# DLRM tower: regroup work rebalanced between ScalarE and VectorE, with the next block's table splits interleaved among the regroups

A Trainium2 kernel in raw Bass, reviewed for correctness before it was run.

## The reference

~~~python
import numpy as np
import jax
import jax.numpy as jnp
def _softmax(x, axis=-1):
    return jax.nn.softmax(x, axis=axis)
def _gelu(x):
    return jax.nn.gelu(x, approximate=True)
def _silu(x):
    return jax.nn.silu(x)
def _sigmoid(x):
    return jax.nn.sigmoid(x)
def _layernorm(x, axis=-1, eps=1e-05):
    m = jnp.mean(x, axis=axis, keepdims=True)
    v = jnp.var(x, axis=axis, keepdims=True)
    return (x - m) / jnp.sqrt(v + eps)
def _scatter_add(tgt, idx, src, axis=0):
    return tgt.at[idx].add(src)
def _segment_sum(src, seg, n):
    return jax.ops.segment_sum(src, seg, n)
kernel_name = 'mk_dlrm_tower_d1_rec_r8_e3bb91'
def setup_inputs(seed: int=0):
    np.random.seed(seed)
    _w = jnp.asarray
    def _rec_inputs():
        import jax
        import jax.numpy as jnp
        _tk = jax.random.key(seed)
        ids = jnp.stack([jax.random.randint(jax.random.fold_in(_tk, 200 + f), (2048,), 0, v, jnp.int32) for f, v in enumerate([125000, 12500, 12500, 1000, 1000, 12500, 1250, 12500, 12500, 1000, 1250, 12500, 12500, 1000, 1000, 12500, 1250, 1000, 1250, 12500, 1000, 1000, 1000, 1000, 1000, 1000])], axis=1)
        tbl_0 = 0.05 * jax.random.normal(jax.random.fold_in(_tk, 500 + 0), (125000, 128), jnp.float32)
        tbl_1 = 0.05 * jax.random.normal(jax.random.fold_in(_tk, 500 + 1), (12500, 128), jnp.float32)
        tbl_2 = 0.05 * jax.random.normal(jax.random.fold_in(_tk, 500 + 2), (12500, 128), jnp.float32)
        tbl_3 = 0.05 * jax.random.normal(jax.random.fold_in(_tk, 500 + 3), (1000, 128), jnp.float32)
        tbl_4 = 0.05 * jax.random.normal(jax.random.fold_in(_tk, 500 + 4), (1000, 128), jnp.float32)
        tbl_5 = 0.05 * jax.random.normal(jax.random.fold_in(_tk, 500 + 5), (12500, 128), jnp.float32)
        tbl_6 = 0.05 * jax.random.normal(jax.random.fold_in(_tk, 500 + 6), (1250, 128), jnp.float32)
        tbl_7 = 0.05 * jax.random.normal(jax.random.fold_in(_tk, 500 + 7), (12500, 128), jnp.float32)
        tbl_8 = 0.05 * jax.random.normal(jax.random.fold_in(_tk, 500 + 8), (12500, 128), jnp.float32)
        tbl_9 = 0.05 * jax.random.normal(jax.random.fold_in(_tk, 500 + 9), (1000, 128), jnp.float32)
        tbl_10 = 0.05 * jax.random.normal(jax.random.fold_in(_tk, 500 + 10), (1250, 128), jnp.float32)
        tbl_11 = 0.05 * jax.random.normal(jax.random.fold_in(_tk, 500 + 11), (12500, 128), jnp.float32)
        tbl_12 = 0.05 * jax.random.normal(jax.random.fold_in(_tk, 500 + 12), (12500, 128), jnp.float32)
        tbl_13 = 0.05 * jax.random.normal(jax.random.fold_in(_tk, 500 + 13), (1000, 128), jnp.float32)
        tbl_14 = 0.05 * jax.random.normal(jax.random.fold_in(_tk, 500 + 14), (1000, 128), jnp.float32)
        tbl_15 = 0.05 * jax.random.normal(jax.random.fold_in(_tk, 500 + 15), (12500, 128), jnp.float32)
        tbl_16 = 0.05 * jax.random.normal(jax.random.fold_in(_tk, 500 + 16), (1250, 128), jnp.float32)
        tbl_17 = 0.05 * jax.random.normal(jax.random.fold_in(_tk, 500 + 17), (1000, 128), jnp.float32)
        tbl_18 = 0.05 * jax.random.normal(jax.random.fold_in(_tk, 500 + 18), (1250, 128), jnp.float32)
        tbl_19 = 0.05 * jax.random.normal(jax.random.fold_in(_tk, 500 + 19), (12500, 128), jnp.float32)
        tbl_20 = 0.05 * jax.random.normal(jax.random.fold_in(_tk, 500 + 20), (1000, 128), jnp.float32)
        tbl_21 = 0.05 * jax.random.normal(jax.random.fold_in(_tk, 500 + 21), (1000, 128), jnp.float32)
        tbl_22 = 0.05 * jax.random.normal(jax.random.fold_in(_tk, 500 + 22), (1000, 128), jnp.float32)
        tbl_23 = 0.05 * jax.random.normal(jax.random.fold_in(_tk, 500 + 23), (1000, 128), jnp.float32)
        tbl_24 = 0.05 * jax.random.normal(jax.random.fold_in(_tk, 500 + 24), (1000, 128), jnp.float32)
        tbl_25 = 0.05 * jax.random.normal(jax.random.fold_in(_tk, 500 + 25), (1000, 128), jnp.float32)
        _rk = jax.random.fold_in(_tk, 7)
        r_bottom_output = -0.000520686 + 1.00062 * jax.random.normal(jax.random.fold_in(_rk, 101), (2048, 128), jnp.float32)
        W_top1 = 0.0456912 * jax.random.normal(jax.random.fold_in(_tk, 801), (479, 512), jnp.float32)
        W_top2 = 0.0441942 * jax.random.normal(jax.random.fold_in(_tk, 802), (512, 256), jnp.float32)
        W_top3 = 0.0625 * jax.random.normal(jax.random.fold_in(_tk, 803), (256, 1), jnp.float32)
        b_top1 = jnp.zeros((512,), jnp.float32)
        b_top2 = jnp.zeros((256,), jnp.float32)
        return (r_bottom_output, ids, tbl_0, tbl_1, tbl_2, tbl_3, tbl_4, tbl_5, tbl_6, tbl_7, tbl_8, tbl_9, tbl_10, tbl_11, tbl_12, tbl_13, tbl_14, tbl_15, tbl_16, tbl_17, tbl_18, tbl_19, tbl_20, tbl_21, tbl_22, tbl_23, tbl_24, tbl_25, W_top1, b_top1, W_top2, b_top2, W_top3)
    r_bottom_output, ids, tbl_0, tbl_1, tbl_2, tbl_3, tbl_4, tbl_5, tbl_6, tbl_7, tbl_8, tbl_9, tbl_10, tbl_11, tbl_12, tbl_13, tbl_14, tbl_15, tbl_16, tbl_17, tbl_18, tbl_19, tbl_20, tbl_21, tbl_22, tbl_23, tbl_24, tbl_25, W_top1, b_top1, W_top2, b_top2, W_top3 = _rec_inputs()
    def _L0_rec_setup():
        import jax, jax.numpy as jnp
        import numpy as np
        NUM_FEATURES = 27
        _TRIU_I, _TRIU_J = np.triu_indices(NUM_FEATURES, k=1)
        key = jax.random.key(seed)
        k1, k2 = jax.random.split(key)
        bottom_output = jax.random.normal(k1, (2048, 128), dtype=jnp.float32)
        embeddings = jax.random.normal(k2, (2048, 26, 128), dtype=jnp.float32)
        return {'bottom_output': bottom_output, 'embeddings': embeddings}
    _L0_rec_all = _L0_rec_setup()
    _L0_rec_in = {k: v for k, v in _L0_rec_all.items() if k in ()}
    del _L0_rec_all
    return {'r_bottom_output': r_bottom_output, 'ids': ids, 'tbl_0': tbl_0, 'tbl_1': tbl_1, 'tbl_2': tbl_2, 'tbl_3': tbl_3, 'tbl_4': tbl_4, 'tbl_5': tbl_5, 'tbl_6': tbl_6, 'tbl_7': tbl_7, 'tbl_8': tbl_8, 'tbl_9': tbl_9, 'tbl_10': tbl_10, 'tbl_11': tbl_11, 'tbl_12': tbl_12, 'tbl_13': tbl_13, 'tbl_14': tbl_14, 'tbl_15': tbl_15, 'tbl_16': tbl_16, 'tbl_17': tbl_17, 'tbl_18': tbl_18, 'tbl_19': tbl_19, 'tbl_20': tbl_20, 'tbl_21': tbl_21, 'tbl_22': tbl_22, 'tbl_23': tbl_23, 'tbl_24': tbl_24, 'tbl_25': tbl_25, 'W_top1': W_top1, 'b_top1': b_top1, 'W_top2': W_top2, 'b_top2': b_top2, 'W_top3': W_top3}
def reference(r_bottom_output, ids, tbl_0, tbl_1, tbl_2, tbl_3, tbl_4, tbl_5, tbl_6, tbl_7, tbl_8, tbl_9, tbl_10, tbl_11, tbl_12, tbl_13, tbl_14, tbl_15, tbl_16, tbl_17, tbl_18, tbl_19, tbl_20, tbl_21, tbl_22, tbl_23, tbl_24, tbl_25, W_top1, b_top1, W_top2, b_top2, W_top3):
    import jax
    import jax.numpy as jnp
    def _L0_rec_ref(bottom_output, embeddings):
        import jax, jax.numpy as jnp
        import numpy as np
        NUM_FEATURES = 27
        _TRIU_I, _TRIU_J = np.triu_indices(NUM_FEATURES, k=1)
        all_emb = jnp.concatenate([bottom_output[:, None, :], embeddings], axis=1)
        gram = jnp.einsum('bfd,bgd->bfg', all_emb, all_emb)
        return gram[:, _TRIU_I, _TRIU_J]
    e = jnp.stack([tbl_0[ids[:, 0]], tbl_1[ids[:, 1]], tbl_2[ids[:, 2]], tbl_3[ids[:, 3]], tbl_4[ids[:, 4]], tbl_5[ids[:, 5]], tbl_6[ids[:, 6]], tbl_7[ids[:, 7]], tbl_8[ids[:, 8]], tbl_9[ids[:, 9]], tbl_10[ids[:, 10]], tbl_11[ids[:, 11]], tbl_12[ids[:, 12]], tbl_13[ids[:, 13]], tbl_14[ids[:, 14]], tbl_15[ids[:, 15]], tbl_16[ids[:, 16]], tbl_17[ids[:, 17]], tbl_18[ids[:, 18]], tbl_19[ids[:, 19]], tbl_20[ids[:, 20]], tbl_21[ids[:, 21]], tbl_22[ids[:, 22]], tbl_23[ids[:, 23]], tbl_24[ids[:, 24]], tbl_25[ids[:, 25]]], axis=1)
    z = _L0_rec_ref(r_bottom_output, e)
    z = z.reshape(z.shape[0], -1)
    h = jnp.concatenate([z, r_bottom_output], axis=1)
    h = jnp.maximum(h @ W_top1 + b_top1, 0.0)
    h = jnp.maximum(h @ W_top2 + b_top2, 0.0)
    y = h @ W_top3
    return y
_drawn_inputs = setup_inputs
def setup_inputs(seed=0):
    import zlib
    import numpy as np
    out = dict(_drawn_inputs(seed))
    spreads = {'b_top1': (0.0, 0.1), 'b_top2': (0.0, 0.1)}
    factors = {}
    for name, (base, spread) in spreads.items():
        noise = np.random.default_rng([zlib.crc32(name.encode()), seed]).standard_normal(out[name].shape)
        drawn = base * np.exp(spread * noise) if base else spread * noise
        out[name] = jnp.asarray(drawn.astype(out[name].dtype))
    for name, factor in factors.items():
        out[name] = (out[name] * factor).astype(out[name].dtype)
    return out
~~~

## The kernel before

This version passed the check below.

~~~python
from contextlib import ExitStack
import concourse.bass as bass
from concourse import mybir
P = 128
D = 128
BATCH = 2048
TABLES = 26
SLOTS = TABLES + 1
BLOCK_TILES = 4
BLOCKS = BATCH // (P * BLOCK_TILES)
TILES = BLOCKS * BLOCK_TILES
BLOCK = P * BLOCK_TILES
HIDDEN1, HIDDEN2 = 512, 256
M1, M2 = HIDDEN1 // P, HIDDEN2 // P
ONEHOT = [3, 4, 9, 13, 14, 17, 20]
ONEHOT_ROWS = 1000
CHUNKS = 8
ROW_PARTS = ONEHOT_ROWS // CHUNKS
NH = len(ONEHOT)
GATHERED = [f for f in range(TABLES) if f not in ONEHOT]
NG = len(GATHERED)
SLOT_TABLES = GATHERED + ONEHOT
GROUP = 4
GROUPS = -(-NG // GROUP)
SIZES = [min(GROUP, NG - GROUP * g) for g in range(GROUPS)]
BLOCK_GROUPS = BLOCK_TILES * GROUPS
RING = 2
QUADRANT = 32
GRAM = SLOTS - 1
TABLE_RING = 3
COLUMNS_FROM = [15, 19, 23, 11]
PAIR_TILES = 4
COLUMN_ROWS = [c + PAIR_TILES - 1 for c in COLUMNS_FROM]
ASIDE = 10
ASIDE_MOVES = [(7, 4, 10), (3, 4, 6), (1, 2, 2)]
FREE_ROW = QUADRANT * 3 + COLUMN_ROWS[3]
assert FREE_ROW + sum(n for _, _, n in ASIDE_MOVES) == P
K1 = PAIR_TILES + 1
F32 = mybir.dt.float32
F32R = mybir.dt.float32r
I32 = mybir.dt.int32
ALU = mybir.AluOpType
ACT = mybir.ActivationFunctionType
def dlrm_tower(nc, xT, ids, onehot_ids, row_numbers, gathered, onehot_tables, w1, b1, w2, b2, w3, out):
    with ExitStack() as ctx:
        def sb(name, shape, dt=F32):
            return ctx.enter_context(nc.sbuf_tensor(name, shape, dt))
        def psum(name, shape):
            return ctx.enter_context(nc.psum_tensor(name, shape, F32))
        def sem(name):
            return ctx.enter_context(nc.semaphore(name))
        identity = sb("identity", [P, P])
        index = [sb(f"index{h}", [P, 2 * NG], I32) for h in range(2)]
        rows = sb("rows", [P, RING, NG, D])
        features = sb("features", [P, BLOCK_TILES, P, SLOTS])
        bottom = sb("bottom", [P, BATCH])
        bottom_hi = sb("bottom_hi", [P, BLOCK], F32R)
        bottom_lo = sb("bottom_lo", [P, BLOCK], F32R)
        row_number = sb("row_number", [P, CHUNKS])
        table_raw = sb("table_raw", [P, 2, CHUNKS, D])
        table_hi = sb("table_hi", [P, TABLE_RING, CHUNKS, D], F32R)
        table_lo = sb("table_lo", [P, TABLE_RING, CHUNKS, D], F32R)
        wanted = sb("wanted", [P, 2, BLOCK], I32)
        pairs = sb("pairs", [P, 2, PAIR_TILES, P])
        aside = sb("aside", [P, 2, ASIDE, P])
        pairs_hi = sb("pairs_hi", [P, PAIR_TILES, BLOCK], F32R)
        pairs_lo = sb("pairs_lo", [P, PAIR_TILES, BLOCK], F32R)
        w1_hi = sb("w1_hi", [P, K1, HIDDEN1], F32R)
        w1_lo = sb("w1_lo", [P, K1, HIDDEN1], F32R)
        w2_hi = sb("w2_hi", [P, M1, HIDDEN2], F32R)
        w2_lo = sb("w2_lo", [P, M1, HIDDEN2], F32R)
        b1_sb = sb("b1_sb", [P, M1])
        b2_sb = sb("b2_sb", [P, M2])
        w3_sb = sb("w3_sb", [P, M2])
        h1 = sb("h1", [P, 2, BLOCK])
        h2 = sb("h2", [P, M2, BLOCK])
        y_sb = sb("y_sb", [1, BLOCK])
        onehot = sb("onehot", [P, CHUNKS, BLOCK], F32R)
        h1_hi = onehot[:, 0:M1]
        h1_lo = onehot[:, M1:2 * M1]
        w1_raw = aside[:].rearrange("p r c n -> p (r c n)").rearrange("p (k n) -> p k n", k=K1)
        w2_raw = h1[:].rearrange("p r n -> p (r n)").rearrange("p (k n) -> p k n", k=M1)
        turned = psum("turned", [P, 2, GROUP, P])
        gram = psum("gram", [P, 2, P // 4, QUADRANT])
        acc = psum("acc", [P, 2, BLOCK])
        index_landed = [sem(f"index_landed{h}") for h in range(2)]
        rows_landed = [[sem(f"rows_landed{r}_{g}") for g in range(GROUPS)] for r in range(RING)]
        bottom_landed = sem("bottom_landed")
        raw_landed = [sem(f"raw_landed{r}") for r in range(2)]
        wanted_landed = [sem(f"wanted_landed{r}") for r in range(2)]
        w1_landed = sem("w1_landed")
        w2_landed = sem("w2_landed")
        small_landed = sem("small_landed")
        row_number_landed = sem("row_number_landed")
        aside_landed = [sem(f"aside_landed{r}") for r in range(2)]
        out_landed = sem("out_landed")
        identity_zero = sem("identity_zero")
        identity_ready = sem("identity_ready")
        transposed = sem("transposed")
        grammed = sem("grammed")
        onehot_used = sem("onehot_used")
        accumulated = sem("accumulated")
        turned_out = sem("turned_out")
        act_regrouped = sem("act_regrouped")
        acc_out = sem("acc_out")
        table_high = sem("table_high")
        weights_high = sem("weights_high")
        dve_regrouped = sem("dve_regrouped")
        table_split = sem("table_split")
        onehot_ready = sem("onehot_ready")
        weights_split = sem("weights_split")
        cleared = sem("cleared")
        slot0_ready = sem("slot0_ready")
        bottom_high = sem("bottom_high")
        bottom_split = sem("bottom_split")
        pairs_high = sem("pairs_high")
        pairs_split = sem("pairs_split")
        h1_high = sem("h1_high")
        h1_split = sem("h1_split")
        gate = {name: sem(f"gate_{name}") for name in ("sp", "pool", "act", "dve")}
        PRIME_TRANSPOSED = RING * GROUPS
        PRIME_TURNED = 2
        PRIME_GRAMMED = BLOCK_TILES
        PRIME_REGROUPED = 2
        PRIME_PAIRS = 2
        PRIME_H1 = 2
        PRIME_OUT = 16
        MLP_FILLS = M1 + M2 + 1
        ACT_QUADRANTS = (0, 1, 2)
        DVE_QUADRANTS = (3,)
        def fills_before(b):
            return b * (NH + MLP_FILLS) + NH
        def fills_before_round(r):
            return 0 if isinstance(r, int) and r == 0 else fills_before(r - 1)
        def at_least(eng, semaphore, count):
            if not (isinstance(count, int) and count <= 0):
                eng.wait_ge(semaphore, count)
        def gated(eng, name, semaphore, count):
            at_least(eng, semaphore, count)
            if not isinstance(count, int):
                eng.sem_inc(gate[name], 1)
        def block_of(t, b):
            return t[:, bass.ds(b * BLOCK, BLOCK)]
        block = ctx.enter_context(nc.Block())
        @block.sync
        def _(sp):
            def load_raw(r, i):
                at_least(sp, table_split, r * NH + (i - 1 if i >= 2 else 0))
                sp.dma_start(table_raw[0:ROW_PARTS, i % 2], onehot_tables[i].rearrange("(p c) d -> p c d", c=CHUNKS)
                             ).then_inc(raw_landed[i % 2], 16)
            def load_wanted(r, i):
                gated(sp, "sp", onehot_ready, (r * NH + (i - 1 if i >= 2 else 0)) * CHUNKS)
                sp.dma_start(wanted[:, i % 2, :], onehot_ids[i:i + 1, bass.ds(r * BLOCK, BLOCK)].to_broadcast([P, BLOCK])
                             ).then_inc(wanted_landed[i % 2], 16)
            def load_index(b, h):
                for r in range(RING):
                    for g in range(GROUPS):
                        gated(sp, "sp", rows_landed[r][g], 16 * SIZES[g] * (2 * (b - 1) + h + 1))
                sp.dma_start(index[h][:], ids[bass.ds(b, 1), h].rearrange("o p i -> (o p) i")).then_inc(
                    index_landed[h], 16)
            def move_aside(b, q):
                sp.wait_ge(act_regrouped, b * BLOCK_TILES + q + 1 + PRIME_REGROUPED)
                sp.wait_ge(dve_regrouped, b * BLOCK_TILES + q + 1 + PRIME_REGROUPED)
                row = FREE_ROW
                for c, columns, n in ASIDE_MOVES:
                    sp.dma_start(pairs[row:row + n, q % 2, 0:columns, :],
                                 aside[0:n, q % 2, c - 1:c - 1 + columns, :]).then_inc(aside_landed[q % 2], 16)
                    row += n
            sp.dma_start(index[0][:], ids[0, 0]).then_inc(index_landed[0], 16)
            load_wanted(0, 0)
            sp.dma_start(row_number[:], row_numbers).then_inc(row_number_landed, 16)
            load_raw(0, 1)
            load_wanted(0, 1)
            sp.dma_start(index[1][:], ids[0, 1]).then_inc(index_landed[1], 16)
            for i in range(2, NH):
                load_raw(0, i)
                load_wanted(0, i)
                if i == 2:
                    sp.dma_start(bottom[:], xT).then_inc(bottom_landed, 16)
            sp.dma_start(w1_raw, w1).then_inc(w1_landed, 16)
            sp.dma_start(w2_raw, w2).then_inc(w2_landed, 16)
            for to, of in ((b1_sb, b1), (b2_sb, b2), (w3_sb, w3)):
                sp.dma_start(to[:], of).then_inc(small_landed, 16)
            with sp.Fori(0, BLOCKS - 1) as b:
                for i in range(2):
                    load_raw(b + 1, i)
                    load_wanted(b + 1, i)
                load_index(b + 1, 0)
                load_raw(b + 1, 2)
                load_raw(b + 1, 3)
                move_aside(b, 0)
                move_aside(b, 1)
                load_index(b + 1, 1)
                move_aside(b, 2)
                move_aside(b, 3)
                for i in range(2, NH):
                    load_wanted(b + 1, i)
                    if i + 2 < NH:
                        load_raw(b + 1, i + 2)
            for q in range(BLOCK_TILES):
                move_aside(BLOCKS - 1, q)
            sp.wait_ge(out_landed, 16 * BLOCKS + PRIME_OUT)
        @block.gpsimd
        def _(pool):
            pool.memset(identity[:], 0.0).then_inc(identity_zero, 1)
            pool.wait_ge(identity_zero, 1)
            pool.affine_select(out=identity[:], in_=identity[:], compare_op=ALU.not_equal, fill=1.0,
                               base=0, pattern=[[-1, P]], channel_multiplier=1).then_inc(identity_ready, 1)
            with pool.Fori(0, BLOCKS) as b:
                for q in range(BLOCK_TILES):
                    if q % 2 == 0:
                        pool.wait_ge(index_landed[q // 2], b * 16 + 16)
                    for g in range(GROUPS):
                        if g == 0:
                            gated(pool, "pool", transposed, b * BLOCK_GROUPS + q * GROUPS + 2)
                        if g == 2:
                            gated(pool, "pool", transposed, b * BLOCK_GROUPS + (q + 1) * GROUPS)
                        for f in range(GROUP * g, GROUP * g + SIZES[g]):
                            at = (q % 2) * NG + f
                            pool.indirect_dma_start(
                                out=rows[:, q % RING, f, :], out_offset=None, in_=gathered[f],
                                in_offset=bass.IndirectOffsetOnAxis(ap=index[q // 2][:, at:at + 1], axis=0),
                            ).then_inc(rows_landed[q % RING][g], 16)
        TURN_SAMPLES = 16
        TURN_TABLE = NH - GROUPS - 1
        @block.tensor
        def _(pe):
            pe.sem_inc(transposed, PRIME_TRANSPOSED)
            pe.sem_inc(grammed, PRIME_GRAMMED)
            def transpose_group(b, q, g):
                n = q * GROUPS + g
                pe.wait_ge(rows_landed[q % RING][g], 16 * SIZES[g] * (2 * b + q // 2 + 1))
                pe.wait_ge(turned_out, b * BLOCK_GROUPS + n - 1 + PRIME_TURNED)
                for i in range(SIZES[g]):
                    last = pe.transpose(turned[:, n % 2, i, :], rows[:, q % RING, GROUP * g + i, :], identity[:])
                last.then_inc(transposed, 1)
            def onehot_lookups(r, turn=None):
                for i in range(NH):
                    base = fills_before_round(r)
                    at_least(pe, acc_out, base if i == 0 else base + i - 1)
                    at_least(pe, table_split, r * NH + i + 1)
                    for c in range(CHUNKS):
                        at_least(pe, onehot_ready, (r * NH + i) * CHUNKS + c + 1)
                        pe.matmul(acc[:, i % 2, :], table_hi[0:ROW_PARTS, i % TABLE_RING, c, :], onehot[0:ROW_PARTS, c, :],
                                  start=(c == 0), stop=False)
                        last = pe.matmul(acc[:, i % 2, :], table_lo[0:ROW_PARTS, i % TABLE_RING, c, :],
                                         onehot[0:ROW_PARTS, c, :], start=False, stop=(c == CHUNKS - 1))
                        if c < CHUNKS - 1:
                            last.then_inc(onehot_used, 1)
                        if turn and c == CHUNKS // 2 and 0 <= i - TURN_TABLE < GROUPS:
                            turn(i - TURN_TABLE)
                    last.then_inc(accumulated, 1)
            def gram_tile(b, q, turn=None):
                pe.wait_ge(turned_out, b * BLOCK_GROUPS + (q + 1) * GROUPS + PRIME_TURNED)
                pe.wait_ge(act_regrouped, b * BLOCK_TILES + q - 1 + PRIME_REGROUPED)
                pe.wait_ge(dve_regrouped, b * BLOCK_TILES + q - 1 + PRIME_REGROUPED)
                for i in range(P):
                    at = QUADRANT * (i % 4)
                    last = pe.matmul(gram[at:at + GRAM, q % 2, i // 4, 0:GRAM],
                                     features[:, q, i, 0:GRAM], features[:, q, i, 1:SLOTS], start=True, stop=True)
                    if turn and (i + 1) % TURN_SAMPLES == 0 and (i + 1) // TURN_SAMPLES <= GROUPS:
                        turn((i + 1) // TURN_SAMPLES - 1)
                last.then_inc(grammed, 1)
            def product(to, w_hi, w_lo, x_hi, x_lo, first, last):
                pe.matmul(to, w_hi, x_hi, start=first, stop=False)
                pe.matmul(to, w_hi, x_lo, start=False, stop=False)
                return pe.matmul(to, w_lo, x_hi, start=False, stop=last)
            def mlp(b, fill, base, turn=None):
                pe.wait_ge(bottom_split, b + 1)
                for m in range(M1):
                    pe.wait_ge(acc_out, base + max(fill - 1, 0))
                    to = acc[:, fill % 2, :]
                    at = slice(m * P, (m + 1) * P)
                    for k in (PAIR_TILES, *range(PAIR_TILES)):
                        if k == 0 and m == 0:
                            pe.wait_ge(pairs_split, b * BLOCK_TILES + BLOCK_TILES + PRIME_PAIRS)
                        x_hi, x_lo = ((bottom_hi[:], bottom_lo[:]) if k == PAIR_TILES
                                      else (pairs_hi[:, k, :], pairs_lo[:, k, :]))
                        last = product(to, w1_hi[:, k, at], w1_lo[:, k, at], x_hi, x_lo,
                                       k == PAIR_TILES, k == PAIR_TILES - 1)
                    last.then_inc(accumulated, 1)
                    if turn:
                        turn(m)
                    fill += 1
                pe.wait_ge(acc_out, base + fill)
                at = [slice(m * P, (m + 1) * P) for m in range(M2)]
                for k, m in [(k, m) for ks in (range(M1 - 1), (M1 - 1,)) for m in range(M2) for k in ks]:
                    if m == 0:
                        pe.wait_ge(h1_split, b * M1 + k + 1 + PRIME_H1)
                    last = product(acc[:, (fill + m) % 2, :], w2_hi[:, k, at[m]], w2_lo[:, k, at[m]],
                                   h1_hi[:, k, :], h1_lo[:, k, :], k == 0, k == M1 - 1)
                    if k == M1 - 1:
                        last.then_inc(accumulated, 1)
                    if turn and (k, m) == (M1 - 2, 0):
                        for g in range(M1, GROUPS):
                            turn(g)
                fill += M2
            def output_layer(b, fill, base):
                pe.wait_ge(acc_out, base + fill)
                for k in range(M2):
                    last = pe.matmul(acc[0:1, fill % 2, :], w3_sb[:, k:k + 1], h2[:, k, :],
                                     start=(k == 0), stop=(k == M2 - 1))
                last.then_inc(accumulated, 1)
            def first_gram(b, between=None):
                pe.wait_ge(slot0_ready, b + 1)
                gram_tile(b, 0, between)
            def block_steps(b, more):
                gram_tile(b, 1, lambda g: transpose_group(b, 2, g))
                gram_tile(b, 2, lambda g: transpose_group(b, 3, g))
                gram_tile(b, 3)
                if more:
                    onehot_lookups(b + 1, lambda g: transpose_group(b, BLOCK_TILES, g))
                    mlp(b, NH, fills_before(b), lambda g: transpose_group(b, BLOCK_TILES + 1, g))
                    fill = NH + MLP_FILLS - 1
                    first_gram(b + 1, lambda g: output_layer(b, fill, fills_before(b)) if g == 1 else None)
                else:
                    mlp(b, 0, fills_before(b))
                    output_layer(b, MLP_FILLS - 1, fills_before(b))
            onehot_lookups(0)
            pe.wait_ge(identity_ready, 1)
            for q in range(2):
                for g in range(GROUPS):
                    transpose_group(0, q, g)
            pe.wait_ge(acc_out, NH)
            pe.wait_ge(cleared, 1)
            pe.wait_ge(weights_split, 2)
            first_gram(0)
            with pe.Fori(0, BLOCKS - 1) as b:
                block_steps(b, True)
            block_steps(BLOCKS - 1, False)
        def regroup(copy, q, quadrants):
            for s in quadrants:
                def of(n, c, columns):
                    return gram[QUADRANT * s:QUADRANT * s + n, q % 2, :, c - 1:c - 1 + columns].rearrange(
                        "f t k -> f k t")
                def to(t, start, n, columns):
                    return t[start:start + n, q % 2, 0:columns, :].rearrange("f k (t s) -> f s k t", s=4)[:, s]
                copy(to(aside, 0, ASIDE, ASIDE), of(ASIDE, 1, ASIDE))
                for j in range(4):
                    last = copy(to(pairs, QUADRANT * j, COLUMN_ROWS[j], PAIR_TILES),
                                of(COLUMN_ROWS[j], COLUMNS_FROM[j], PAIR_TILES))
            return last
        @block.scalar
        def _(act):
            act.sem_inc(turned_out, PRIME_TURNED)
            act.sem_inc(act_regrouped, PRIME_REGROUPED)
            act.sem_inc(out_landed, PRIME_OUT)
            def turned_group(b, q, g):
                if g == 0:
                    act.wait_ge(grammed, b * BLOCK_TILES + q + 1 - BLOCK_TILES + PRIME_GRAMMED)
                n = q * GROUPS + g
                act.wait_ge(transposed, b * BLOCK_GROUPS + n + 1 + PRIME_TRANSPOSED)
                at = 1 + GROUP * g
                nc.scalar.copy(features[:, q % BLOCK_TILES, :, at:at + SIZES[g]].rearrange("d b f -> d f b"),
                               turned[:, n % 2, 0:SIZES[g], :]).then_inc(turned_out, 1)
            def turned_tile(b, q):
                for g in range(GROUPS):
                    turned_group(b, q, g)
            def regroup_tile(b, q):
                act.wait_ge(grammed, b * BLOCK_TILES + q + 1 + PRIME_GRAMMED)
                act.wait_ge(pairs_split, b * BLOCK_TILES + q - 1 + PRIME_PAIRS)
                regroup(nc.scalar.copy, q, ACT_QUADRANTS).then_inc(act_regrouped, 1)
            def table_high_part(r, i):
                uses = (NH + 1 - i % 2) // 2
                act.wait_ge(raw_landed[i % 2], 16 * (r * uses + i // 2 + 1))
                if i >= TABLE_RING:
                    act.wait_ge(accumulated, fills_before_round(r) + i + 1 - TABLE_RING)
                nc.scalar.copy(table_hi[0:ROW_PARTS, i % TABLE_RING], table_raw[0:ROW_PARTS, i % 2]).then_inc(
                    table_high, 1)
            def onehot_out(r, turned_of=None):
                for i in range(NH):
                    if turned_of and 0 <= i - TURN_TABLE < GROUPS:
                        turned_of(i - TURN_TABLE)
                    act.wait_ge(accumulated, fills_before_round(r) + i + 1)
                    nc.scalar.copy(features[:, :, :, 1 + NG + i].rearrange("d q b -> d (q b)"),
                                   acc[:, i % 2, :]).then_inc(acc_out, 1)
                    if i + TABLE_RING < NH:
                        table_high_part(r, i + TABLE_RING)
            def mlp_out(b, fill, base, turned_of=None):
                for m in range(M1):
                    act.wait_ge(accumulated, base + fill + 1)
                    act.wait_ge(h1_split, b * M1 + m - 1 + PRIME_H1)
                    nc.scalar.activation(h1[:, m % 2, :], acc[:, fill % 2, :], ACT.Relu,
                                         bias=b1_sb[:, m:m + 1]).then_inc(acc_out, 1)
                    if turned_of:
                        turned_of(m)
                    fill += 1
                if turned_of:
                    for g in range(M1, GROUPS):
                        turned_of(g)
                for m in range(M2):
                    act.wait_ge(accumulated, base + fill + 1)
                    nc.scalar.activation(h2[:, m, :], acc[:, fill % 2, :], ACT.Relu,
                                         bias=b2_sb[:, m:m + 1]).then_inc(acc_out, 1)
                    fill += 1
                act.wait_ge(accumulated, base + fill + 1)
                act.wait_ge(out_landed, 16 * b + PRIME_OUT)
                nc.scalar.copy(y_sb[:], acc[0:1, fill % 2, :]).then_inc(acc_out, 1)
                gated(act, "act", acc_out, base + fill + 1)
                act.dma_start(out[:, bass.ds(b * BLOCK, BLOCK)], y_sb[:]).then_inc(out_landed, 16)
            def block_steps(b, more):
                if more:
                    table_high_part(b + 1, 0)
                    table_high_part(b + 1, 1)
                turned_tile(b, 2)
                regroup_tile(b, 0)
                if more:
                    table_high_part(b + 1, 2)
                turned_tile(b, 3)
                for q in range(1, BLOCK_TILES):
                    regroup_tile(b, q)
                if more:
                    onehot_out(b + 1, lambda g: turned_group(b, BLOCK_TILES, g))
                    mlp_out(b, NH, fills_before(b), lambda g: turned_group(b, BLOCK_TILES + 1, g))
                else:
                    mlp_out(b, 0, fills_before(b))
            act.dma_start(table_raw[0:ROW_PARTS, 0], onehot_tables[0].rearrange("(p c) d -> p c d", c=CHUNKS)
                          ).then_inc(raw_landed[0], 16)
            for i in range(TABLE_RING):
                table_high_part(0, i)
            onehot_out(0)
            turned_tile(0, 0)
            act.wait_ge(w1_landed, 16)
            nc.scalar.copy(w1_hi[:], w1_raw).then_inc(weights_high, 1)
            act.wait_ge(w2_landed, 16)
            nc.scalar.copy(w2_hi[:], w2_raw).then_inc(weights_high, 1)
            turned_tile(0, 1)
            act.wait_ge(small_landed, 3 * 16)
            act.wait_ge(cleared, 1)
            act.wait_ge(weights_split, 2)
            with act.Fori(0, BLOCKS - 1) as b:
                block_steps(b, True)
            block_steps(BLOCKS - 1, False)
        @block.vector
        def _(dve):
            dve.sem_inc(dve_regrouped, PRIME_REGROUPED)
            dve.sem_inc(pairs_split, PRIME_PAIRS)
            dve.sem_inc(h1_split, PRIME_H1)
            def table_low_part(r, i):
                dve.wait_ge(table_high, r * NH + i + 1)
                dve.tensor_tensor(table_lo[0:ROW_PARTS, i % TABLE_RING], table_raw[0:ROW_PARTS, i % 2],
                                  table_hi[0:ROW_PARTS, i % TABLE_RING], ALU.subtract).then_inc(table_split, 1)
            def onehot_chunk(r, i, c):
                if c == 0:
                    uses = (NH + 1 - i % 2) // 2
                    dve.wait_ge(wanted_landed[i % 2], 16 * (r * uses + i // 2 + 1))
                if i >= 1:
                    if c < CHUNKS - 1:
                        dve.wait_ge(onehot_used, (r * NH + i - 1) * (CHUNKS - 1) + c + 1)
                    else:
                        dve.wait_ge(accumulated, fills_before_round(r) + i)
                dve.tensor_scalar(onehot[0:ROW_PARTS, c, :], wanted[0:ROW_PARTS, i % 2, :],
                                  row_number[0:ROW_PARTS, c:c + 1], None, ALU.is_equal).then_inc(onehot_ready, 1)
            def onehots(r, i):
                if i >= TABLE_RING:
                    table_low_part(r, i)
                for c in range(CHUNKS):
                    onehot_chunk(r, i, c)
            def fill_slot0(b):
                gated(dve, "dve", slot0_ready, b)
                dve.tensor_copy(features[:, :, :, 0].rearrange("d q b -> d (q b)"), block_of(bottom, b)).then_inc(
                    slot0_ready, 1)
            def split_bottom(b):
                gated(dve, "dve", bottom_split, b)
                dve.tensor_copy(bottom_hi[:], block_of(bottom, b)).then_inc(bottom_high, 1)
                gated(dve, "dve", bottom_high, b + 1)
                dve.tensor_tensor(bottom_lo[:], block_of(bottom, b), bottom_hi[:], ALU.subtract).then_inc(bottom_split, 1)
            def regroup_tile(b, q):
                dve.wait_ge(grammed, b * BLOCK_TILES + q + 1 + PRIME_GRAMMED)
                dve.wait_ge(pairs_split, b * BLOCK_TILES + q - 1 + PRIME_PAIRS)
                regroup(dve.tensor_copy, q, DVE_QUADRANTS).then_inc(dve_regrouped, 1)
            def split_tile(b, q):
                dve.wait_ge(act_regrouped, b * BLOCK_TILES + q + 1 + PRIME_REGROUPED)
                dve.wait_ge(dve_regrouped, b * BLOCK_TILES + q + 1 + PRIME_REGROUPED)
                dve.wait_ge(aside_landed[q % 2], 16 * len(ASIDE_MOVES) * (2 * b + q // 2 + 1))
                at = slice(q * P, (q + 1) * P)
                dve.tensor_copy(pairs_hi[:, :, at], pairs[:, q % 2]).then_inc(pairs_high, 1)
                dve.wait_ge(pairs_high, b * BLOCK_TILES + q + 1)
                dve.tensor_tensor(pairs_lo[:, :, at], pairs[:, q % 2], pairs_hi[:, :, at],
                                  ALU.subtract).then_inc(pairs_split, 1)
            def block_steps(b, more):
                if more:
                    table_low_part(b + 1, 0)
                    table_low_part(b + 1, 1)
                for q in range(BLOCK_TILES):
                    regroup_tile(b, q)
                    if more:
                        for c in (2 * q, 2 * q + 1):
                            onehot_chunk(b + 1, 0, c)
                    if more and q == 0:
                        table_low_part(b + 1, 2)
                    if q:
                        split_tile(b, q - 1)
                if more:
                    for i in range(1, NH):
                        onehots(b + 1, i)
                        if i == SPLIT_AFTER:
                            split_tile(b, BLOCK_TILES - 1)
                else:
                    split_tile(b, BLOCK_TILES - 1)
                for m in range(M1):
                    dve.wait_ge(acc_out, fills_before(b) + (NH if more else 0) + m + 1)
                    dve.tensor_copy(h1_hi[:, m, :], h1[:, m % 2, :]).then_inc(h1_high, 1)
                    dve.wait_ge(h1_high, b * M1 + m + 1)
                    dve.tensor_tensor(h1_lo[:, m, :], h1[:, m % 2, :], h1_hi[:, m, :],
                                      ALU.subtract).then_inc(h1_split, 1)
                if more:
                    fill_slot0(b + 1)
                    split_bottom(b + 1)
            SPLIT_AFTER = 4
            dve.memset(pairs[:], 0.0).then_inc(cleared, 1)
            dve.wait_ge(row_number_landed, 16)
            onehots(0, 0)
            for i in range(TABLE_RING):
                table_low_part(0, i)
                if i:
                    onehots(0, i)
            for i in range(TABLE_RING, NH):
                onehots(0, i)
            dve.wait_ge(bottom_landed, 16)
            fill_slot0(0)
            split_bottom(0)
            dve.wait_ge(weights_high, 2)
            dve.tensor_tensor(w1_lo[:], w1_raw, w1_hi[:], ALU.subtract).then_inc(weights_split, 1)
            dve.tensor_tensor(w2_lo[:], w2_raw, w2_hi[:], ALU.subtract).then_inc(weights_split, 1)
            dve.wait_ge(weights_split, 2)
            dve.wait_ge(cleared, 1)
            with dve.Fori(0, BLOCKS - 1) as b:
                block_steps(b, True)
            block_steps(BLOCKS - 1, False)
def layer1_rows():
    import numpy as np
    feature = [0] + [1 + t for t in SLOT_TABLES]
    number = {}
    for f in range(SLOTS):
        for g in range(f + 1, SLOTS):
            number[f, g] = number[g, f] = len(number) // 2
    at = np.full((P, PAIR_TILES), -1)
    for k in range(PAIR_TILES):
        for j in range(4):
            g = COLUMNS_FROM[j] + k
            for f in range(g):
                at[QUADRANT * j + f, k] = number[feature[f], feature[g]]
        row = FREE_ROW
        for c, columns, n in ASIDE_MOVES:
            if k < columns:
                for f in range(c + k):
                    at[row + f, k] = number[feature[f], feature[c + k]]
            row += n
    return at, len(number) // 2
def kernel(**inputs):
    import numpy as np
    import concourse.bacc as bacc
    from concourse.bass_utils import run_bass_kernel_spmd
    a = {name: np.asarray(v) for name, v in inputs.items()}
    at, pairs = layer1_rows()
    w1 = np.zeros((P, K1, HIDDEN1), np.float32)
    w1[:, :PAIR_TILES][at >= 0] = a["W_top1"][at[at >= 0]]
    w1[:, PAIR_TILES] = a["W_top1"][pairs:]
    arrays = {
        "in_xT": a["r_bottom_output"].T,
        "in_ids": a["ids"][:, GATHERED].reshape(BLOCKS, 2, 2, P, NG).transpose(0, 1, 3, 2, 4).reshape(BLOCKS, 2, P, 2 * NG),
        "in_onehot_ids": a["ids"][:, ONEHOT].T,
        "in_row_numbers": np.arange(P * CHUNKS, dtype=np.float32).reshape(P, CHUNKS),
        "in_w1": w1,
        "in_b1": a["b_top1"].reshape(M1, P).T,
        "in_w2": a["W_top2"].reshape(M1, P, HIDDEN2).transpose(1, 0, 2),
        "in_b2": a["b_top2"].reshape(M2, P).T,
        "in_w3": a["W_top3"].reshape(M2, P).T,
    }
    for f in range(TABLES):
        arrays[f"in_tbl_{f}"] = a[f"tbl_{f}"]
    arrays = {name: np.ascontiguousarray(x) for name, x in arrays.items()}
    nc = bacc.Bacc("TRN2", target_bir_lowering=False, num_devices=1)
    ap = {name: nc.dram_tensor(name, x.shape, mybir.dt.from_np(x.dtype), kind="ExternalInput").ap()
          for name, x in arrays.items()}
    out = nc.dram_tensor("out", (BATCH, 1), F32, kind="ExternalOutput").ap()
    dlrm_tower(nc, ap["in_xT"], ap["in_ids"], ap["in_onehot_ids"], ap["in_row_numbers"],
               [ap[f"in_tbl_{f}"] for f in GATHERED], [ap[f"in_tbl_{f}"] for f in ONEHOT],
               ap["in_w1"], ap["in_b1"], ap["in_w2"], ap["in_b2"], ap["in_w3"],
               out.rearrange("n o -> o n"))
    r = run_bass_kernel_spmd(nc, [arrays], core_ids=[0])
    return r.results[0]["out"]
~~~

## The change

The change evens out the per-tile regroup of the Gram matrices by giving two PSUM quadrants to ScalarE and two to VectorE, where the split was three to one. It also moves the next block's first two table splits off the front of each block, and the third later. ScalarE now makes one table's high part after each of the first three regroups, and VectorE makes the matching low part one tile later. The current block's regroups, which gate the Gram matmuls, can then start sooner.

~~~diff
--- before.py
+++ after.py
@@ -125,10 +125,10 @@
         PRIME_PAIRS = 2
         PRIME_H1 = 2
         PRIME_OUT = 16
         MLP_FILLS = M1 + M2 + 1
-        ACT_QUADRANTS = (0, 1, 2)
-        DVE_QUADRANTS = (3,)
+        ACT_QUADRANTS = (0, 1)
+        DVE_QUADRANTS = (2, 3)
         def fills_before(b):
             return b * (NH + MLP_FILLS) + NH
         def fills_before_round(r):
             return 0 if isinstance(r, int) and r == 0 else fills_before(r - 1)
@@ -398,18 +398,14 @@
                 nc.scalar.copy(y_sb[:], acc[0:1, fill % 2, :]).then_inc(acc_out, 1)
                 gated(act, "act", acc_out, base + fill + 1)
                 act.dma_start(out[:, bass.ds(b * BLOCK, BLOCK)], y_sb[:]).then_inc(out_landed, 16)
             def block_steps(b, more):
-                if more:
-                    table_high_part(b + 1, 0)
-                    table_high_part(b + 1, 1)
-                turned_tile(b, 2)
-                regroup_tile(b, 0)
-                if more:
-                    table_high_part(b + 1, 2)
-                turned_tile(b, 3)
-                for q in range(1, BLOCK_TILES):
+                for q in range(BLOCK_TILES):
+                    if q < 2:
+                        turned_tile(b, 2 + q)
                     regroup_tile(b, q)
+                    if more and q < TABLE_RING:
+                        table_high_part(b + 1, q)
                 if more:
                     onehot_out(b + 1, lambda g: turned_group(b, BLOCK_TILES, g))
                     mlp_out(b, NH, fills_before(b), lambda g: turned_group(b, BLOCK_TILES + 1, g))
                 else:
@@ -478,18 +474,15 @@
                 dve.wait_ge(pairs_high, b * BLOCK_TILES + q + 1)
                 dve.tensor_tensor(pairs_lo[:, :, at], pairs[:, q % 2], pairs_hi[:, :, at],
                                   ALU.subtract).then_inc(pairs_split, 1)
             def block_steps(b, more):
-                if more:
-                    table_low_part(b + 1, 0)
-                    table_low_part(b + 1, 1)
                 for q in range(BLOCK_TILES):
                     regroup_tile(b, q)
                     if more:
                         for c in (2 * q, 2 * q + 1):
                             onehot_chunk(b + 1, 0, c)
-                    if more and q == 0:
-                        table_low_part(b + 1, 2)
+                    if more and q:
+                        table_low_part(b + 1, q - 1)
                     if q:
                         split_tile(b, q - 1)
                 if more:
                     for i in range(1, NH):
~~~

## The check

The check is the build for the chip, then a run in the instruction-level simulator with its race detector on. The run must end, and the outputs must be finite and agree with the reference within bounds. The ways it can end:

A. it passes
B. a data race: two accesses to the same memory (SBUF, PSUM or DRAM) that nothing orders, a PSUM bank conflict among them
C. a semaphore race: a wait that different increments can meet, or an increment or clear that is not ordered with a wait and can change what the wait sees
D. deadlock or hang: instructions wait on each other for ever, whether the build finds the cycle, the simulator stops, or the run times out
E. NaN or inf turns up in an output or on the way
F. wrong values: finite, but they differ from the reference by more than the check allows
G. a read of memory that was never written or still holds another tile's data, or an access out of bounds
H. the build refuses the kernel: no space, an operand or instruction that the hardware rules do not allow, or a check of the builder such as low-precision accumulation
I. the chip stops the program with an error

## The review, before the run

Numbers used below: NH = 7, BLOCK_TILES = 4, GROUPS = 5, TABLE_RING = 3, `table_raw` has two slots, and `table_split` is not primed.

**Quadrant split: safe.**
- ScalarE reads `gram` at partitions 0 and 32, VectorE at 64 and 96. The quadrants are disjoint, so sharing a bank does not collide; the Trainium skill's PSUM page makes bank × quadrant the unit.
- Destinations in `pairs` and `aside` are interleaved by `[:, s]`, so the two engines write disjoint elements.
- Each regroup still increments once, on its last copy. `move_aside`, `split_tile` and `gram_tile` wait on both counters.
- At most 26 rows and columns up to 25 are read, and the matmuls write all of those.
- VectorE's quadrant 2 copies have the form that its quadrant 3 copies already had, with one tensor input each.

**Reuse of `pairs` and `aside`: safe.** Both regroups wait for `pairs_split` of tile q-2. That increment follows `aside_landed` for the same slot. `w1_raw` aliases `aside`, and both engines wait for `weights_split` 2 before the loop.

**`table_hi`/`table_lo` slots: safe.** ScalarE has waited for all of the previous round's `accumulated` counts in `onehot_out` before it writes tables 0 to 2 of the next round. `table_low_part` still follows `table_high`, and the order of increments is unchanged.

**`table_raw` refills against the new VectorE order: the least trusted place.** Nothing in SP's program changed. In each trip it runs `load_raw(b + 1, 2)`, `load_raw(b + 1, 3)` and only then `move_aside(b, 0)`. `load_raw` begins with `at_least(sp, table_split, r * NH + (i - 1 if i >= 2 else 0))`, which blocks SP's in-order stream.

Trip b = 0, engine by engine:
- The prologue leaves `table_split` at 7.
- SP: `load_raw(1, 0)` and `load_raw(1, 1)` need 7 and pass. The `wanted` loads need `onehot_ready` 56, which is met. `load_index(1, 0)` needs only the first gathers. `load_raw(1, 2)` needs 8 and `load_raw(1, 3)` needs 9.
- ScalarE: `turned_tile(0, 2)`, `regroup_tile(0, 0)`, `table_high_part(1, 0)`, then `turned_tile(0, 3)`, `regroup_tile(0, 1)`, `table_high_part(1, 1)`. Raw tables 0 and 1 have been requested, so it is not held up there.
- VectorE, q = 0: `regroup_tile(0, 0)` and chunks 0 and 1. The condition `if more and q:` skips a low part.
- VectorE, q = 1: `regroup_tile(0, 1)`, chunks 2 and 3, `table_low_part(1, 0)`, which takes `table_split` to 8. Then comes `split_tile(0, 0)`.
- `split_tile(0, 0)` waits for `aside_landed[0]` ≥ 16·3·1 = 48. Only the three DMAs of `move_aside(0, 0)` supply those.
- SP has passed `load_raw(1, 2)` at 8 and stands at `load_raw(1, 3)`, waiting for 9, so it has not reached `move_aside(0, 0)`.
- The ninth increment is `table_low_part(1, 1)`, which VectorE issues at q = 2, after `split_tile(0, 0)`.

This is a cycle: VectorE waits for SP's aside move, and SP waits for VectorE's second low part. No other engine increments `table_split` or can supply `aside_landed[0]`.

The earlier order avoided it. Low parts 0 and 1 came before the q loop, so `table_split` reached 9 before any `split_tile`.

The remaining engines then drain. `regroup_tile(0, 2)` on ScalarE needs `pairs_split` 0+2-1+2 = 3, which `split_tile(0, 0)` would have given. The tensor engine also stops, since `gram_tile(0, 3)` waits for tile 2's regroups.

**Could something else come first?** The prologue is unchanged apart from nothing the loop depends on. Before the stall, no new unordered access appears: the load into raw slot 0 waits for 8, after both readers of table 0. Shapes and dtypes are legal as before, so a build refusal is unlikely. Numerics are untouched.

Chances: A 2%, B 1%, C 1%, D 94%, E 0%, F 1%, G 0%, H 1%, I 0%.

Forecast: D

## The result

The version deadlocked.

~~~text
DeadlockException: Deadlock detected!
simulate(): machine quiescent with 21 timeline(s) still parked — deadlock:
  core 0 I-1488: parked on DeviceAcquire { device: Engine { engine: PE, component: WAIT_STAGE }, role: OTHER, parts: DeviceParts { mask: 65535, mode: 0 } }
  core 0 I-1488: parked on SemWait { wait: SyncWait { sync_type: semaphore, id: 137, ant_name: Some("onehot_ready"), wait_mode: sem_ge_reg, wait_value: None, wait_reg: Some("PE_tmp_1485") }, receive_overhead_ns: 29 }
  core 0 I-1489: parked on DeviceAcquire { device: Engine { engine: PE, component: WAIT_STAGE }, role: OTHER, parts: DeviceParts { mask: 65535, mode: 0 } }
  core 0 I-1491: parked on DeviceAcquire { device: Engine { engine: PE, component: WAIT_STAGE }, role: OTHER, parts: DeviceParts { mask: 65535, mode: 0 } }
  core 0 I-153: parked on SemWait { wait: SyncWait { sync_type: semaphore, id: 136, ant_name: Some("table_split"), wait_mode: sem_ge_reg, wait_value: None, wait_reg: Some("SP_tmp_150") }, receive_overhead_ns: 0 }
  core 0 I-2856: parked on SemWait { wait: SyncWait { sync_type: semaphore, id: 144, ant_name: Some("pairs_split"), wait_mode: sem_ge_reg, wait_value: None, wait_reg: Some("Activation_tmp_2754") }, receive_overhead_ns: 8 }
  core 0 I-2857: parked on DeviceAcquire { device: Engine { engine: Activation, component: WAIT_STAGE }, role: OTHER, parts: DeviceParts { mask: 65535, mode: 0 } }
  core 0 I-2858: parked on DeviceAcquire { device: Engine { engine: Activation, component: WAIT_STAGE }, role: OTHER, parts: DeviceParts { mask: 65535, mode: 0 } }
  core 0 I-2859: parked on DeviceAcquire { device: Engine { engine: Activation, component: WAIT_STAGE }, role: OTHER, parts: DeviceParts { mask: 65535, mode: 0 } }
  core 0 I-2860: parked on DeviceAcquire { device: Engine { engine: Activation, component: WAIT_STAGE }, role: OTHER, parts: DeviceParts { mask: 65535, mode: 0 } }
  core 0 I-2861: parked on DeviceAcquire { device: Engine { engine: Activation, component: WAIT_STAGE }, role: OTHER, parts: DeviceParts { mask: 65535, mode: 0 } }
  core 0 I-2862: parked on DeviceAcquire { device: Engine { engine: Activation, component: WAIT_STAGE }, role: OTHER, parts: DeviceParts { mask: 65535, mode: 0 } }
  core 0 I-2863: parked on DeviceAcquire { device: Engine { engine: Activation, component: WAIT_STAGE }, role: OTHER, parts: DeviceParts { mask: 65535, mode: 0 } }
  core 0 I-2864: parked on DeviceAcquire { device: Engine { engine: Activation, component: WAIT_STAGE }, role: OTHER, parts: DeviceParts { mask: 65535, mode: 0 } }
[cut]
~~~

## The repair

A later version passed the same check. Against the failing version:

~~~diff
--- before.py
+++ after.py
@@ -186,13 +186,13 @@
                     load_raw(b + 1, i)
                     load_wanted(b + 1, i)
                 load_index(b + 1, 0)
-                load_raw(b + 1, 2)
-                load_raw(b + 1, 3)
                 move_aside(b, 0)
                 move_aside(b, 1)
+                load_raw(b + 1, 2)
+                move_aside(b, 2)
+                load_raw(b + 1, 3)
+                move_aside(b, 3)
                 load_index(b + 1, 1)
-                move_aside(b, 2)
-                move_aside(b, 3)
                 for i in range(2, NH):
                     load_wanted(b + 1, i)
                     if i + 2 < NH:
~~~

## Why

The fault lies between one changed engine program and one that was left alone.

SP's loop is unchanged. In code order it runs `load_raw(b + 1, 2)`, `load_raw(b + 1, 3)`, then `move_aside(b, 0)`. Each `load_raw` first waits through `at_least(sp, table_split, r * NH + (i - 1 if i >= 2 else 0))`.

VectorE's loop was changed to `if more and q:` with `table_low_part(b + 1, q - 1)`. In code order it now runs `table_low_part(b + 1, 0)` and `split_tile(b, 0)` at q = 1, then `table_low_part(b + 1, 1)` at q = 2.

So on SP the wait for table 3 stands before the first aside move. On VectorE the first split stands before the second low part.

Trip b = 0, counted:
- The prologue leaves `table_split` at 7, and `table_low_part(1, 0)` makes it 8.
- SP passes `load_raw(1, 2)`, which needs 8, and stops at `load_raw(1, 3)`, which needs 9.
- VectorE enters `split_tile(0, 0)`, which needs `aside_landed[0]` ≥ 48. Only the three DMAs of `move_aside(0, 0)` supply that, and SP has not reached them.
- The ninth `table_split` would come from `table_low_part(1, 1)`, which VectorE has not reached.

SP waits for VectorE and VectorE for SP. The rest of the dump follows:
- ScalarE needs `pairs_split` 3 in `regroup_tile(0, 2)` and finds 2. This is the parked `pairs_split` wait.
- The tensor engine gets past `gram_tile(0, 3)`, which needs count 3 - 1 + 2 = 4, that is, tile 1's regroups. In `onehot_lookups(1)` it finds `table_split` at 8, as needed. VectorE has made chunks 0 to 3, so `onehot_ready` stands at 60, and chunk 4 needs 61. This is the parked `onehot_ready` wait.

All three printed semaphore waits are `sem_ge_reg`, which fits waits inside the loop. The values and the trip are not printed; they come from the count. VectorE's own park is not among the printed lines.

The repair puts `move_aside(b, 0)` and `move_aside(b, 1)` before both loads, and `load_raw(b + 1, 3)` after `move_aside(b, 2)`. Each `table_split` and `dve_regrouped` wait of SP in that stretch is then fed by VectorE work that needs no later SP step:
- `split_tile(0, 0)` and `split_tile(0, 1)` wait for moves that now stand before both loads in SP's stream.
- Count 8 comes at q = 1 and count 9 at q = 2, before `split_tile(0, 1)`.
- `load_raw(1, 2)` still precedes the point where ScalarE needs table 2, in `table_high_part(1, 2)`.

That cures the cycle by reordering; no wait was weakened.

By the same count, moving only `load_raw(b + 1, 3)` behind `move_aside(b, 0)` would also break it (not run). `load_raw(b + 1, 2)` was not in the cycle, because its count of 8 arrives before `split_tile(0, 0)`. Moving `load_index(b + 1, 1)` to the end has no part in the cure by this count (not run separately): SP never reached it in the stalled trip, and the gathers it waits for need only transposes and index loads that SP issued earlier.

The quadrant split is not at fault. It and the ScalarE and VectorE orders all stay in the version that passed. ScalarE's later high parts do not close the cycle either: even with early high parts, VectorE's second low part would still stand after `split_tile(0, 0)` (not run).

## On a chip

It would hang on a chip too: the code's own semaphore waits form the cycle, and SP and VectorE each work through their stream in order. The Trainium skill's page "Debugging Trainium Hangs" names an unsatisfiable set of semaphore waits as a cause of kernel hangs, ending in an execution timeout. No run on a chip is shown.

## The review in hindsight

The review forecast the deadlock and named the cycle. The deciding step was to read SP's unchanged program against VectorE's new order with real counts: `table_split` at 8 when `load_raw(1, 3)` needs 9, and `aside_landed[0]` needing 48 from a `move_aside(0, 0)` that stands behind that load. Its prediction that ScalarE would stop on `pairs_split` matches the dump, which does not print the value 3.

One step was wrong: "The tensor engine also stops, since `gram_tile(0, 3)` waits for tile 2's regroups." The line `pe.wait_ge(act_regrouped, b * BLOCK_TILES + q - 1 + PRIME_REGROUPED)` gives 4 for q = 3. With the priming of 2, tile 1's regroup reaches that. The tensor engine therefore went on and stopped in the lookups, at `onehot_ready`, as the dump shows. The review wrote the count out for ScalarE's wait but not for this one. The cycle itself did not depend on it.

## What to carry to other kernels

When work is moved later on one engine, find every other engine's wait that counts that work, and check what stands behind the wait in that engine's in-order stream. Here SP's program was untouched, yet a refill wait in it now blocked the move that the delayed work needed first. Write both streams side by side with the counter's value at each step, and take the priming into every count.
